# A change to a kernel

A Trainium2 kernel in Tile for eight cores. Each change is traced through the code before it is run; then its result is given, and at the end why.

## The inputs

From the reference program:

~~~python
kernel_name = 'mk_adj_resnorm_d2_adj_r2_6adcec'
_drawn_inputs = setup_float32
def setup_float32(seed: int=0):
    np.random.seed(seed)
    _w = jnp.asarray
    def _rec_inputs():
        import jax
        import jax.numpy as jnp
        _gk = jax.random.key(0)
        x = -0.0002928 + 1 * jax.random.normal(jax.random.fold_in(_gk, 1), (8192, 128), jnp.float32)
        _a = jax.random.bernoulli(jax.random.fold_in(_gk, 2), 0.000488281, (8192, 8192))
        _a = jnp.logical_or(_a, jnp.eye(8192, dtype=bool))
        _af = _a.astype(jnp.float32)
        _af = _af * jax.random.uniform(jax.random.fold_in(_gk, 3), (8192, 8192), jnp.float32, 0.05, 6.10351e-05)
        adj = _af
        return (x, adj)
    x, adj = _rec_inputs()
    def _L0_gnn_setup():
        import jax, jax.numpy as jnp
        import numpy as np
        N_NODES = 8192
        D_FEAT = 128
        key = jax.random.key(0)
        k1, k2, k3, k4 = jax.random.split(key, 4)
        X = jax.random.normal(k1, (N_NODES, D_FEAT), dtype=jnp.float32)
        A_hat = jax.random.uniform(k2, (N_NODES, N_NODES), dtype=jnp.float32) / N_NODES
        w = jax.random.uniform(k3, (N_NODES,), dtype=jnp.float32)
        W_agg = jax.random.normal(k4, (D_FEAT, D_FEAT), dtype=jnp.float32) / np.sqrt(D_FEAT)
        return {'X': X, 'A_hat': A_hat, 'w': w, 'W_agg': W_agg}
    _L0_gnn_all = _L0_gnn_setup()
    _L0_gnn_in = {k: v for k, v in _L0_gnn_all.items() if k in ('w', 'W_agg')}
    del _L0_gnn_all
    def _L1_gnn_setup():
        import jax, jax.numpy as jnp
        import numpy as np
        N = 8192
        F_IN = 128
        F_OUT = 128
        EPS = 0.0001
        key = jax.random.key(0)
        k1, k2, k3 = jax.random.split(key, 3)
        features = jax.random.normal(k1, (N, F_IN), dtype=jnp.float32)
        adj = jax.random.uniform(k2, (N, N), dtype=jnp.float32)
        limit = float(np.sqrt(6.0 / (F_IN + F_OUT)))
        weight = jax.random.uniform(k3, (F_IN, F_OUT), dtype=jnp.float32, minval=-limit, maxval=limit)
        return {'features': features, 'adj': adj, 'weight': weight}
    _L1_gnn_all = _L1_gnn_setup()
    _L1_gnn_in = {k: v for k, v in _L1_gnn_all.items() if k in ('weight',)}
    del _L1_gnn_all
    return {'x': x, 'adj': adj, 'L0_gnn_w': _L0_gnn_in['w'], 'L0_gnn_W_agg': _L0_gnn_in['W_agg'], 'L1_gnn_weight': _L1_gnn_in['weight']}
def setup_float32(seed=0):
    import zlib
    import numpy as np
    out = dict(_drawn_inputs(seed))
    spreads = {}
    factors = {}
    for name, (base, spread) in spreads.items():
        noise = np.random.default_rng([zlib.crc32(name.encode()), seed]).standard_normal(out[name].shape)
        drawn = base * np.exp(spread * noise) if base else spread * noise
        out[name] = jnp.asarray(drawn.astype(out[name].dtype))
    for name, factor in factors.items():
        out[name] = (out[name] * factor).astype(out[name].dtype)
    return out
def setup_inputs():
    return {k: jnp.asarray(v).astype(jnp.bfloat16) for k, v in setup_float32(0).items()}
~~~

## The kernel

This version passes the check below.

~~~python
from contextlib import ExitStack
import concourse.bass as bass
from concourse import mybir
from concourse.libnrt import PhysicalAddress, get_dma_mask_from_physical, logical_to_physical_core_id
F32 = mybir.dt.float32
BF16 = mybir.dt.bfloat16
ACTF = mybir.ActivationFunctionType
ALU = mybir.AluOpType
ENG = mybir.EngineType
NB = 4
NK = 8
NR = 8
P = 128
NSTAGE = 7
SPLIT = 48
XG = ((0, 2), (2, 5), (5, 8))
NG = len(XG)
NF = 2
ARRIVED = 3 * 16 + 4 * 8
def input_shard_spec():
    return {
        "adj": (("core_a", "core_b", "hbm"), None),
        "x": (("core_a", "core_b", "hbm"), None),
        "L0_gnn_w": (("core_a", "core_b", "hbm"),),
    }
class Plan:
    def __init__(self, ahead):
        self.tasks = {}
        self.ahead = ahead
    def add(self, name, eng, dur, deps=(), prio=0, lat=0.0, emit=None):
        self.tasks[name] = dict(eng=eng, dur=dur, deps=list(deps), prio=prio, lat=lat, emit=emit, n=len(self.tasks))
    def order(self):
        done, start, free = {}, {}, {}
        left = dict(self.tasks)
        while left:
            best = {}
            for name, t in left.items():
                if any(d not in done for d in t["deps"]):
                    continue
                ready = max([done[d] for d in t["deps"]], default=0.0)
                if t["eng"] == "dma" and t["prio"] and next(n for n in left if left[n]["eng"] == "dma" and left[n]["prio"]) != name:
                    continue
                best.setdefault(t["eng"], []).append((ready, name))
            pick = None
            for eng, c in best.items():
                f = free.get(eng, 0.0)
                s = max(f, min(r for r, _ in c))
                seen = s
                if eng in self.ahead:
                    urgent = [(left[n]["prio"], max(f, r)) for r, n in c if left[n]["prio"] <= 0 and r <= s + self.ahead[eng]]
                    if urgent:
                        seen = s = min(urgent)[1]
                    else:
                        seen = s + self.ahead[eng]
                name = min((n for r, n in c if r <= s), key=lambda n: (left[n]["prio"], left[n]["n"]))
                if pick is None or (seen, left[name]["n"]) < pick[:2]:
                    pick = (seen, left[name]["n"], name, s)
            name, s = pick[2:]
            t = left.pop(name)
            start[name] = s
            free[t["eng"]] = s + t["dur"]
            done[name] = s + t["dur"] + t["lat"]
        return sorted(start, key=lambda n: (start[n], self.tasks[n]["n"])), start
def kernel(tc, ins, outs):
    nc = tc.nc
    x, adj, wv, W0, W1 = (ins[k] for k in ("x", "adj", "L0_gnn_w", "L0_gnn_W_agg", "L1_gnn_weight"))
    out = outs[0]
    x_k = x[:, :].rearrange("(p e) d -> p (e d)", p=P, e=NK)
    w_k = wv[:].rearrange("(p e) -> p e", p=P, e=NK)
    a_k = adj[:, :].rearrange("(qq ii e) (r q c) -> e qq q ii r c", qq=4, ii=32, e=NK, r=NR, q=4, c=256)
    o_k = out[:, :].rearrange("(r p e) d -> p r e d", r=NR, p=P, e=NK)
    with ExitStack() as es:
        const = es.enter_context(tc.tile_pool(name="const", bufs=1))
        stage = es.enter_context(tc.tile_pool(name="stage", bufs=NSTAGE))
        work = es.enter_context(tc.tile_pool(name="work", bufs=2))
        ps0 = es.enter_context(tc.tile_pool(name="ps0", bufs=2, space=bass.MemoryType.PSUM))
        ps1 = es.enter_context(tc.tile_pool(name="ps1", bufs=1, space=bass.MemoryType.PSUM))
        psw = es.enter_context(tc.tile_pool(name="psw", bufs=2, space=bass.MemoryType.PSUM))
        Xs = const.tile([P, NR, NK, P], BF16, name="Xs")
        Xf = Xs[:].rearrange("p r e d -> p (r e d)")
        X1 = const.tile([P, NK, NR, P], BF16, name="X1")
        At = [const.tile([P, 32, 2, 4, 32], F32, name=f"At{b}") for b in range(NB)]
        w0 = const.tile([P, P], BF16, name="w0")
        w1 = const.tile([P, P], BF16, name="w1")
        w1l = const.tile([P, P], BF16, name="w1l")
        w1e = const.tile([P, P + 1], BF16, name="w1e")
        xo = const.tile([P, NK, P], BF16, name="xo")
        wl = const.tile([P, NK], BF16, name="wl")
        sg = const.tile([P, NK], F32, name="sg")
        sc = const.tile([P, NK], F32, name="sc")
        sel = const.tile([P, 1], F32, name="sel")
        eps = const.tile([P, 1], F32, name="eps")
        dmy = const.tile([P, 1], F32, name="dmy")
        wrm = const.tile([P, 4 * P], BF16, name="wrm")
        x1o = const.tile([P, NK, P], BF16, name="x1o")
        snd = [const.tile([P, P], BF16, name=f"snd{k}") for k in range(NK)]
        ones = const.tile([P, P], F32, name="ones")
        part = const.tile([P, P], F32, name="part")
        inv = const.tile([P, P], F32, name="inv")
        xe = const.tile([P, P], F32, name="xe")
        hc = const.tile([P, P], BF16, name="hc")
        osd = [const.tile([P, 2, P], BF16, name=f"osd{b}") for b in range(NB)]
        yp = [const.tile([P, P], BF16, name=f"yp{n}") for n in range(2)]
        acc1 = [ps1.tile([P, 2, P], F32, name=f"acc1_{k}") for k in range(NB)]
        nc.vector.memset(eps[:], 1e-5)
        nc.vector.memset(wrm[:], 0.0)
        nc.gpsimd.memset(ones[:], 1.0)
        for y in yp:
            nc.gpsimd.memset(y[:], 1.0)
        for k in range(NK):
            nc.gpsimd.memset(snd[k][:, P - 1:P], 1.0)
        nc.gpsimd.iota(sel[:], pattern=[[0, 1]], base=-(P - 1), channel_multiplier=1, allow_small_or_imprecise_dtypes=True)
        cc = es.enter_context(tc.collective(
            replica_groups=[list(range(8))], shared_outs=[X1[:], Xs[:]], sems=2 * NK + 1 + NG))
        es.enter_context(tc.manual_schedule(engines={ENG.PE, ENG.DVE, ENG.Activation, ENG.Pool}))
        def consts():
            nc.scalar.activation(sg[:], wl[:], ACTF.Sigmoid)
            nc.scalar.activation(dmy[:], eps[:], ACTF.Abs_reciprocal_sqrt)
            nc.vector.tensor_scalar(sc[:], sg[:], -1.0, 2.0, op0=ALU.mult, op1=ALU.add)
        def late_consts():
            nc.gpsimd.dma_start(out=w1[:], in_=W1[:, :])
            nc.gpsimd.dma_start(out=w1l[:], in_=W1[P - 1:P, :].broadcast_to([P, P]))
            nc.gpsimd.tensor_sub(w1e[:, :P], w1[:], w1l[:])
            nc.gpsimd.tensor_scalar(w1e[:, P:], sel[:], 0.0, None, op0=ALU.is_equal)
        def moving(b):
            return At[b][:].rearrange("p t c a i -> p t (c a i)").bitcast(BF16).rearrange("p t (i two) -> p t i two", two=2)
        T = {}
        def everywhere(sends):
            for arm in tc.SwitchCoreId([ENG.Pool]):
                me = arm.logical % NR
                for slot, src, sem in sends:
                    sides = {}
                    for r in range(NR):
                        phys = logical_to_physical_core_id(arm.logical - me + r, arm.node_id_4)
                        pa = PhysicalAddress.from_phys(phys, node_id=arm.node_id_4)
                        mask = get_dma_mask_from_physical(arm.pa.phys, phys)
                        sides.setdefault(mask, []).append(bass.Dst(slot(me)) if r == me else bass.Dst(
                            slot(me), rid=pa.rid, pnc=pa.pnc, write_sem=sem.sem))
                    for mask in sorted(sides):
                        cc.remote_dma_fused([bass.RemoteDMATransfer(
                            srcs=[bass.Src(src)], dsts=sides[mask], dma_engine_mask=mask)])
        def gather_x():
            xf = xo[:].rearrange("p e d -> p (e d)")
            nc.sync.dma_start(out=xf, in_=x_k)
            everywhere([(lambda me, e0=e0, e1=e1: Xf[:, (me * NK + e0) * P:(me * NK + e1) * P],
                         xf[:, e0 * P:e1 * P], cc.sems[2 * NK + 1 + g]) for g, (e0, e1) in enumerate(XG)])
            for g, (e0, e1) in enumerate(XG):
                cc.wait_inc(cc.sems[2 * NK + 1 + g], ARRIVED, acquire=[Xs[:, :, e0:e1]])
            nc.gpsimd.dma_start(out=wl[:], in_=w_k)
            nc.gpsimd.dma_start(out=w0[:], in_=W0[:, :])
        def load_a(k, qq):
            st = T["st", k, qq] = stage.tile([P, NR, 256], BF16, name="st")
            for q in range(4):
                nc.sync.dma_start(out=st[32 * q:32 * q + 32], in_=a_k[k, qq, q])
        def transpose(k, qq, h):
            nc.vector.transpose(
                At[k // 2][:, 16 * h:16 * h + 16, k % 2, qq].rearrange("p (r b) i -> p r b i", b=NB),
                T["st", k, qq][:, 4 * h:4 * h + 4].rearrange("p r c -> p (r c)").bitcast(F32).rearrange(
                    "p (r jj b) -> p r b jj", r=4, b=NB))
        def l0(k, h, steps):
            if ("acc", k) not in T:
                T["acc", k] = ps0.tile([P, 8, 64], F32, name="acc0")
            acc = T["acc", k]
            Ab = moving(k // 2)
            c0 = (k % 2) * P + 64 * h
            for r, e in steps:
                nc.tensor.matmul(acc[:, h], Xs[:, r, e], Ab[:, r * 4 + e // 2, c0:c0 + 64, e % 2],
                                 start=(r == 0 and e == 0 and h == 0),
                                 stop=(r == NR - 1 and e == NK - 1), skip_group_check=True)
        def copy0(k):
            y = T["y", k] = work.tile([P, P], BF16, name="y0")
            nc.scalar.copy(y[:], T["acc", k][:, 0:2].rearrange("p h i -> p (h i)"))
        def mmz0(k):
            z = T["z", k] = psw.tile([P, 4 * P], F32, name="z")
            nc.tensor.matmul(z[:, :P], T["y", k][:], w0[:], start=True, stop=True)
        def relu0(k):
            t = T["t", k] = work.tile([P, P], F32, name="t0")
            nc.scalar.activation(t[:], T["z", k][:, :P], ACTF.Relu, scale=sg[:, k:k + 1])
        def stats(h, key, p0=0, p1=P):
            tag = str(key[0])
            st = work.tile([P, 6], F32, name=f"bs{tag}")
            mv = work.tile([P, 2], F32, name=f"mv{tag}")
            nc.vector.bn_stats(st[p0:p1], h[p0:p1])
            nc.vector.bn_aggr(mv[p0:p1], st[p0:p1])
            T[key] = [h, mv]
        def root(key, p0=0, p1=P):
            rs = work.tile([P, 1], F32, name=f"rs{key[0]}")
            nc.scalar.activation(rs[p0:p1], T[key][1][p0:p1, 1:2], ACTF.Abs_reciprocal_sqrt, bias=eps[p0:p1])
            T[key].append(rs)
        def normal(eng, dst, w, key, p0=0, p1=P):
            h, mv, rs = T[key]
            eng.tensor_scalar(dst, h[p0:p1, :w], mv[p0:p1, 0:1], rs[p0:p1], op0=ALU.subtract, op1=ALU.mult)
        def ln0(k):
            h_ = work.tile([P, P], F32, name="h0")
            nc.vector.scalar_tensor_tensor(h_[:], xo[:, k], sc[:, k:k + 1], T["t", k][:], op0=ALU.mult, op1=ALU.add)
            stats(h_, (0, k))
        def exch(k):
            h_, mv, rs = T[0, k]
            if k < NF:
                everywhere([(lambda me: X1[:, k, me], snd[k][:], cc.sems[k])])
                inc = ARRIVED
            else:
                inc = cc.remote_dma_broadcast_einops(X1[:, k], snd[k][:], remote_sem=cc.sems[k], repeat="R p d -> S p R d")
            nc.gpsimd.tensor_scalar(x1o[:, k], h_[:], mv[:, 0:1], rs[:], op0=ALU.subtract, op1=ALU.mult)
            if k == NK - 1:
                nc.gpsimd.tensor_scalar(xe[:], x1o[:, k], 1e-4, None, op0=ALU.add)
            cc.wait_inc(cc.sems[k], inc, acquire=[X1[:, k]])
        A = lambda n, h: (n, acc1[n][:, h])
        pieces = [(i, 0, P, A(i % 4, i // 4)) for i in range(NK - 1)]
        pieces += [(NK - 1, SPLIT, P, A(3, 1)), (NK - 1, 0, SPLIT, A(1, 0))]
        NI = len(pieces)
        started = set()
        def columns(n):
            _, p0, p1, _ = pieces[n]
            return [(a, a + 64) for a in (0, 64)] if p1 - p0 == P else [(p0, p1)]
        def l1(k, n, a, z):
            i, p0, p1, (bank, acc) = pieces[n]
            Ab = moving(i // 2)
            c0 = (i % 2) * P
            bank = (bank, n == NI - 1)
            for r in range(NR):
                nc.tensor.matmul(acc[:, a:z], X1[:, k, r], Ab[:, r * 4 + k // 2, c0 + a:c0 + z, k % 2],
                                 start=bank not in started, stop=k == NK - 1 and r == NR - 1, skip_group_check=True)
                started.add(bank)
        def rowsum(j):
            c0 = (NK - 1) % 2 * P + 16 * j
            nc.vector.reduce_sum(part[:, 16 * j:16 * j + 16], moving(NB - 1)[:, :, c0:c0 + 16].rearrange(
                "p t i two -> p i t two"), axis=mybir.AxisListType.XY)
        def spread():
            T["sum"] = ps0.tile([P, 8, 64], F32, name="acc0")
            nc.tensor.matmul(T["sum"][:, 0:2].rearrange("p h i -> p (h i)"), ones[:], part[:], start=True, stop=True)
        def invert():
            nc.vector.reciprocal(inv[:], T["sum"][:, 0:2].rearrange("p h i -> p (h i)"))
        def scale1(n):
            _, p0, p1, (_, acc) = pieces[n]
            y = T["y1", n] = yp[n - NI]
            nc.vector.tensor_tensor(y[:, p0:p1], acc[:, p0:p1], inv[:, p0:p1], op=ALU.mult)
        def last1(n):
            p1 = pieces[n][2]
            h_ = work.tile([P, P], F32, name="h1")
            nc.vector.scalar_tensor_tensor(h_[:p1], T["z1", n][:p1, :P], 0.0, xe[:p1], op0=ALU.max, op1=ALU.add)
            stats(h_, (1, n), 0, p1)
        def centre(n):
            p1 = pieces[n][2]
            h, mv = T[1, n][:2]
            nc.vector.tensor_scalar(hc[:p1], h[:p1], mv[:p1, 0:1], None, op0=ALU.subtract)
        def finish(n, dst):
            p1 = pieces[n][2]
            nc.vector.tensor_scalar(dst, hc[:p1], T[1, n][2][:p1], None, op0=ALU.mult)
        def copy1(n):
            _, p0, p1, (_, acc) = pieces[n]
            y = T["y1", n] = work.tile([P, P], BF16, name="y1")
            nc.scalar.copy(y[:, p0:p1], acc[:, p0:p1])
        def mmz1(n):
            z = T["z1", n] = psw.tile([P, 4 * P], F32, name="z")
            nc.tensor.matmul(z[:, :P + 1], T["y1", n][:], w1e[:], start=True, stop=True)
        def recip1(n):
            p0, p1 = 0, pieces[n][2]
            rr = T["rr", n] = work.tile([P, 1], F32, name="rr")
            nc.vector.reciprocal(rr[p0:p1], T["z1", n][p0:p1, P:P + 1])
        def relu1(n):
            p0, p1 = 0, pieces[n][2]
            t = T["t1", n] = work.tile([P, P], F32, name="t1")
            z, rr = T["z1", n], T["rr", n]
            nc.scalar.activation(t[p0:p1], z[p0:p1, :P], ACTF.Relu, scale=rr[p0:p1])
        def ln1(n):
            i, p0, p1 = pieces[n][0], 0, pieces[n][2]
            h_ = work.tile([P, P], F32, name="h1")
            nc.vector.scalar_tensor_tensor(h_[p0:p1], T["t1", n][p0:p1], 1e-4, x1o[p0:p1, i], op0=ALU.add, op1=ALU.add)
            stats(h_, (1, n), p0, p1)
        def store(n):
            i, p0, p1, _ = pieces[n]
            b, c = i // 2, i % 2
            if b < NB - 1:
                if c == 0:
                    return
                Ost = Xf[:, 2048 * b:2048 * b + 2048].rearrange("p (r c d) -> p r c d", r=NR, c=2)
                inc = cc.remote_dma_broadcast_einops(Ost, osd[b][:], remote_sem=cc.sems[NK + n], repeat="R p c d -> S p R c d")
                cc.wait_inc(cc.sems[NK + n], inc, acquire=[Ost])
                nc.sync.dma_start(out=o_k[:, :, 2 * b:2 * b + 2].rearrange("p r e d -> p r (e d)"),
                                  in_=Ost.rearrange("p r c d -> p r (c d)"))
                return
            Ost = Xf[:, 2048 * b:2048 * b + 2048].rearrange("p (r c d) -> p r c d", r=NR, c=2)
            mine = Ost[p0:p1, :, c]
            inc = cc.remote_dma_broadcast_einops(mine, osd[b][p0:p1, c], remote_sem=cc.sems[NK + n], repeat="R p d -> S p R d")
            cc.wait_inc(cc.sems[NK + n], inc, acquire=[mine])
            if c == 1:
                for a, z in ((p0, p0 + 32), (p0 + 32, p1)):
                    nc.sync.dma_start(out=o_k[a:z, :, 2 * b:2 * b + 2].rearrange("p r e d -> p r (e d)"),
                                      in_=Ost[a:z].rearrange("p r c d -> p r (c d)"))
        def warm(n):
            for _ in range(n):
                nc.tensor.matmul(acc1[3][:].rearrange("p a i -> p (a i)"), wrm[:, :P], wrm[:, :2 * P], start=True, stop=True)
        gather_x()
        warm(52)
        pl = Plan({"dve": 0.45, "pe": 0.05})
        halves = [(k, qq) for k in range(NK) for qq in range(4)]
        loads = [("A", n) for n in range(32)]
        small = {}
        pl.add("start", "dma", 1.15 + 0.76)
        for g, (e0, e1) in enumerate(XG):
            pl.add(("X", g), "p2p", (4.5 if g == 0 else 0.0) + 1.2 * (e1 - e0))
        pl.add("own", "own", 3.5)
        for g in range(NG):
            pl.add(("S", g), "dma", 0.2 * (XG[g][1] - XG[g][0]), ["own"])
        for ld in loads:
            deps = [("T", ld[1] - NSTAGE, 1)] if ld[0] == "A" and ld[1] >= NSTAGE else []
            for q in range(3):
                pl.add(ld + (q,), "dma", 0.397 + small.get(ld, 0), deps, prio=1)
            emit = lambda kq=halves[ld[1]]: load_a(*kq)
            pl.add(ld, "dma", 0.397 + small.get(ld, 0), deps, prio=1, lat=1.0)
            pl.add(("I",) + ld, "sp", 0.1, deps, emit=emit)
        pl.add("C", "dve", 0.1, [("X", NG - 1)], emit=consts)
        pl.add("W", "pool", 2.0, [("x", 3)], emit=late_consts)
        for n, (k, qq) in enumerate(halves):
            for h in range(2):
                pl.add(("T", n, h), "dve", 0.61, [("A", n)], prio=1, lat=0.12, emit=lambda k=k, qq=qq, h=h: transpose(k, qq, h))
        for k in range(NK):
            for h in range(2):
                td = [("T", 4 * k + 2 * h + a, c) for c in range(2) for a in range(2)]
                if k < 2:
                    for g, (e0, e1) in enumerate(XG):
                        steps = [(r, e) for r in range(NR) for e in range(e0, e1)]
                        pl.add(("M", k, h, g), "pe", 0.265 * (e1 - e0), td + [("X", g)], prio=1,
                               emit=lambda k=k, h=h, steps=steps: l0(k, h, steps))
                else:
                    for c in range(2):
                        steps = [(r, e) for r in range(4 * c, 4 * c + 4) for e in range(NK)]
                        pl.add(("M", k, h, c), "pe", 1.06, td[:2 * c + 2], prio=1,
                               emit=lambda k=k, h=h, steps=steps: l0(k, h, steps))
            md = [m for m in pl.tasks if m[0] == "M" and m[1] == k]
            pl.add(("c0", k), "act", 0.36, md, lat=0.18, emit=lambda k=k: copy0(k))
            pl.add(("z0", k), "pe", 0.07, [("c0", k)], lat=0.2, emit=lambda k=k: mmz0(k))
            pl.add(("r0", k), "act", 0.25, [("z0", k), "C"], lat=0.2, emit=lambda k=k: relu0(k))
            pl.add(("n0", k), "dve", 0.8, [("r0", k)], lat=0.2, prio=1, emit=lambda k=k: ln0(k))
            pl.add(("q0", k), "act", 0.19, [("n0", k)], lat=0.14, emit=lambda k=k: root((0, k)))
            pl.add(("e0", k), "dve", 0.26, [("q0", k)], lat=0.0, prio=0 if k < NF else 1, emit=lambda k=k: normal(nc.vector, snd[k][:, :P - 1], P - 1, (0, k)))
            pl.add(("x", k), "pool", 0.1, [("e0", k)], lat=1.4, emit=lambda k=k: exch(k))
            pl.add(("d", k), "dma", 0.23 if k < NF else 0.73, [("x", k)], lat=2.2 if k < NF else 0.55, prio=0)
            for n, (i, p0, p1, _) in enumerate(pieces):
                for a, z in columns(n):
                    pl.add(("L", k, n, a), "pe", max(0.204, 0.00414 * (z - a)), [("d", k)] + [("T", 4 * i + c, 1) for c in range(a // 32, (z + 31) // 32)],
                           prio=2 + n + k / 100, emit=lambda k=k, n=n, a=a, z=z: l1(k, n, a, z))
        for j in range(8):
            pl.add(("R", j), "dve", 1.15, [("T", 4 * NK - 4 + j // 2, 1), ("e0", NK - 1)], lat=0.1, prio=1, emit=lambda j=j: rowsum(j))
        pl.add("sum", "pe", 0.3, [("R", j) for j in range(8)] + [("c0", NK - 2)], lat=0.2, prio=1, emit=spread)
        pl.add("inv", "dve", 0.9, ["sum"], lat=0.1, prio=1, emit=invert)
        for n, (i, p0, p1, _) in enumerate(pieces):
            cols, p0 = columns(n), 0
            dst = osd[i // 2][:p1, i % 2]
            zd = [("c1", n)] + ([("b1" if n < NI else "n1", n - 2)] if n >= 2 else [])
            ld = [("L", k, n, a) for k in range(NK) for a, _ in cols]
            if n < NI - 2:
                pl.add(("c1", n), "act", 0.36, ld, lat=0.18, emit=lambda n=n: copy1(n))
                pl.add(("z1", n), "pe", 0.07, zd, lat=0.1, emit=lambda n=n: mmz1(n))
                pl.add(("a1", n), "dve", 0.1, [("z1", n), "W"], lat=0.1, emit=lambda n=n: recip1(n))
                pl.add(("b1", n), "act", 0.25, [("a1", n)], lat=0.2, emit=lambda n=n: relu1(n))
                pl.add(("n1", n), "dve", 0.75, [("b1", n)], lat=0.2, emit=lambda n=n: ln1(n))
                pl.add(("q1", n), "act", 0.19, [("n1", n)], lat=0.14, emit=lambda n=n, p0=p0, p1=p1: root((1, n), p0, p1))
                pl.add(("e1", n), "dve", 0.26, [("q1", n)],
                       emit=lambda n=n, p0=p0, p1=p1, dst=dst: normal(nc.vector, dst, P, (1, n), p0, p1))
            else:
                pl.add(("c1", n), "dve", 0.2, ld + ["inv"], lat=0.18, emit=lambda n=n: scale1(n))
                pl.add(("z1", n), "pe", 0.07, zd, lat=0.2, emit=lambda n=n: mmz1(n))
                pl.add(("n1", n), "dve", 0.75, [("z1", n)], lat=0.12, emit=lambda n=n: last1(n))
                pl.add(("q1", n), "act", 0.19, [("n1", n)], lat=0.14, emit=lambda n=n, p0=p0, p1=p1: root((1, n), p0, p1))
                if n == NI - 1:
                    pl.add(("h1", n), "dve", 0.26, [("n1", n)], emit=lambda n=n: centre(n))
                    pl.add(("e1", n), "dve", 0.16, [("q1", n), ("h1", n)], emit=lambda n=n, dst=dst: finish(n, dst))
                else:
                    pl.add(("e1", n), "dve", 0.26, [("q1", n)],
                           emit=lambda n=n, p0=p0, p1=p1, dst=dst: normal(nc.vector, dst, P, (1, n), p0, p1))
            pl.add(("s", n), "pool", 0.1, [("e1", n)], lat=2.0, emit=lambda n=n: store(n))
        for t in ("c1", "z1", "n1", "q1", "h1", "e1"):
            pl.tasks[t, NI - 1]["prio"] = -1
        seq, start = pl.order()
        pe_free = None
        for name in seq:
            t = pl.tasks[name]
            if t["eng"] == "pe":
                if pe_free is not None and start[name] - pe_free > 1.0:
                    warm(int((start[name] - pe_free - 0.3) / 0.131))
                pe_free = start[name] + t["dur"]
            if pl.tasks[name]["emit"]:
                pl.tasks[name]["emit"]()
~~~

## The check

Each version is built for the chip and then run in the instruction-level simulator with its race detector on. The run must end, and the outputs must be finite and agree with the reference within bounds. A version can fail by a data race, a semaphore race, a deadlock, NaN or inf, wrong values, a read of memory that it has not written, or a refusal by the build. The simulator fills memory that was never written with NaN and refuses most reads of bytes that still belong to an earlier tile. Tile gives a tile its slot at its first write; tiles of one tag take their slots in the order in which the code first writes them, while other ready work may be reordered; a deadlock over slots is found when the kernel is built.

## Change 1, to the kernel above

~~~diff
--- before.py
+++ after.py
@@ -342,9 +342,9 @@
                     pl.add(("L", k, n, a), "pe", max(0.204, 0.00414 * (z - a)), [("d", k)] + [("T", 4 * i + c, 1) for c in range(a // 32, (z + 31) // 32)],
                            prio=2 + n + k / 100, emit=lambda k=k, n=n, a=a, z=z: l1(k, n, a, z))
         for j in range(8):
-            pl.add(("R", j), "dve", 1.15, [("T", 4 * NK - 4 + j // 2, 1), ("e0", NK - 1)], lat=0.1, prio=1, emit=lambda j=j: rowsum(j))
-        pl.add("sum", "pe", 0.3, [("R", j) for j in range(8)] + [("c0", NK - 2)], lat=0.2, prio=1, emit=spread)
-        pl.add("inv", "dve", 0.9, ["sum"], lat=0.1, prio=1, emit=invert)
+            pl.add(("R", j), "dve", 1.15, [("T", 4 * NK - 4 + j // 2, 1), ("e0", NK - 1)], lat=0.1, emit=lambda j=j: rowsum(j))
+        pl.add("sum", "pe", 0.3, [("R", j) for j in range(8)] + [("c0", NK - 2)], lat=0.2, emit=spread)
+        pl.add("inv", "dve", 0.9, ["sum"], lat=0.1, emit=invert)
         for n, (i, p0, p1, _) in enumerate(pieces):
             cols, p0 = columns(n), 0
             dst = osd[i // 2][:p1, i % 2]
~~~

### Trace

1. The only hunk edits three `pl.add` lines. `("R", j)` for j = 0..7 (rowsum into `part`, DVE), `"sum"` (PE, PSUM tag `acc0`) and `"inv"` (DVE, `inv`) lose `prio=1` and take the default `prio=0`. No buffer, shape, semaphore or operand changes. What changes is the order from `Plan.order()`, which `manual_schedule` fixes on PE, DVE, Activation and Pool.

2. Does any consumer now come before its producer? `order` skips a task while `any(d not in done ...)`. R waits for `("T", 28 + j // 2, 1)` and `("e0", 7)`, `"sum"` for all R, `"inv"` for `"sum"`, and c1(7) and c1(8) for `"inv"`. `part`, `T["sum"]` and `inv` are therefore still written before they are read.

3. Does `spread` take a live `acc0` slot? Tag `acc0` has bufs=2 and tiles k = 0..7; the sum is the ninth, in the slot of k = 6. Its deps include c0(6), and R follows e0(7), hence c0(7). The old readers precede it, so PSUM closes.

4. DVE order. The selector takes the minimum of `(prio, n)` among ready tasks. R is added before every `a1`, `n1` and `e1`, so its n is smaller, and the priority is now equal. From the end of e0(7) all eight R are ready (T(31) precedes M(7), which precedes e0(7)). Eight times 1.15 is 9.2 us in which R wins every pick. Only piece 8's tasks have prio -1, and those wait for `inv`. So a1(0), and with it b1(0), comes no sooner than about 9.3 us after e0(7).

5. What does Activation emit in that window? x(7) costs 0.1 + 1.4 and d(7) 0.73 + 0.55, so L(7, n) opens 2.8 us after e0(7). `c1(n)` depends on `ld` only. L priority is `2 + n + k / 100`, so low pieces complete first, about 0.53 us per (k, n).

6. How many pieces have k < 7 done by then? Loads take 32 × 1.59 = 51 us plus about 8 us of sends and start, so M(7) ends near 62 and e0(7) near 65. L opens near 22. Up to 62, PE has 40 us minus M(2..7), about 25, leaving near 15; another 5 to 6 us follow until d(7) near 67.8. That makes about 38 pairs; pieces 0..4 need 35. L(7,0)..L(7,4) then take 2.65 us, and c1(4) becomes ready near 70.5. The last R ends near 74.2 and b1(0) follows after that. These times are hand estimates, with a margin of some 4 us.

7. Is c1(4) ahead of b1(0) harmless? `copy1` does `work.tile([P, P], BF16, name="y1")` with bufs=2. c1(0) takes slot 0, c1(1) slot 1, c1(2) slot 0 after z1(0), c1(3) slot 1 after z1(1). z1(0) and z1(1) have no b1 dependency, so those pass. c1(4) needs slot 0 back from y1(2), whose reader is `mmz1(2)`.

8. When can mmz1(2) run? Its plan dep is `("b1", n - 2)`, that is b1(0), and its tile `z` (bufs=2 in `psw`) needs the slot of z1(0), which relu1(0) reads as b1(0). So z1(2) waits for b1(0). On Activation b1(0) stands behind c1(4). `manual_schedule` fixes the order on Activation, so b1(0) cannot overtake.

9. The cycle is c1(4) → release of y1(2) → mmz1(2) → release of z1(0) → relu1(0) → behind c1(4) on Activation. The plan models no `y1` slot edge, so the selector cannot avoid it. With the old `prio=1`, a1(0) outranked R as soon as z1(0) was done, and b1(0) kept ahead of c1(4).

10. Other places: `h1` and `mv1` with bufs=2 rely on e1(n-2) before n1(n); at equal priority the lower n favours that, and it is not needed for the finding. The warm matmuls into `acc1[3]` depend on planned PE gaps over 1.0 us, and a backlog of L leaves none before piece 3's bank is used.

11. Weighing: no race, value or space fault appears. The slot cycle over `y1` and `z` follows from the emitted order; the one uncertainty is the estimate that c1(4) is planned before b1(0). The forecast is a deadlock, found when the kernel is built.

Verdict before the run: it deadlocks (chance of passing: 13 in 100).

### Result

The version deadlocked.

~~~text
concourse.bass_interp.DeadlockException: Deadlock detected!
Tile y1_7465 (needed by I-7466, InstTensorCopy from kernel.py::253) is waiting for a slot of tag 'y1' (without tag= or offset=, a tile's tag is its name) of pool 'work' (bufs=2); all of that tag's slots are held by y1_7420, y1_7447.
Tile z_7595 (needed by I-7596, InstMatmult from kernel.py::256) is waiting for a slot of tag 'z' (without tag= or offset=, a tile's tag is its name) of pool 'psw' (bufs=2); all of that tag's slots are held by z_7400, z_7418.
If the tiles on a line above must be live at the same time, raise bufs= for their tag or give some of them another tag.
Core 0, ins I-7567, InstTensorCopy from kernel.py::253 deadlocked waiting for instruction I-7466, InstTensorCopy from kernel.py::253 to start in instruction I-7567
Core 0, ins I-7583, InstActivation from kernel.py::265 deadlocked waiting for instruction I-7567, InstTensorCopy from kernel.py::253 to start in instruction I-7583
Core 0, ins I-7593, InstActivation from kernel.py::265 deadlocked waiting for instruction I-7583, InstActivation from kernel.py::265 to start in instruction I-7593
Core 0, ins I-7597, InstMatmult from kernel.py::222 deadlocked waiting for instruction I-7596, InstMatmult from kernel.py::256 to start in instruction I-7597
Core 0, ins I-7598, InstMatmult from kernel.py::222 deadlocked waiting for instruction I-7597, InstMatmult from kernel.py::222 to start in instruction I-7598
Core 0, ins I-7599, InstMatmult from kernel.py::222 deadlocked waiting for instruction I-7598, InstMatmult from kernel.py::222 to start in instruction I-7599
Core 0, ins I-7603, InstMatmult from kernel.py::222 deadlocked waiting for instruction I-7602, InstMatmult fro
~~~

## Why change 1 failed

Another version passed the same check. Against the failing version:

~~~diff
--- before.py
+++ after.py
@@ -342,7 +342,7 @@
                     pl.add(("L", k, n, a), "pe", max(0.204, 0.00414 * (z - a)), [("d", k)] + [("T", 4 * i + c, 1) for c in range(a // 32, (z + 31) // 32)],
                            prio=2 + n + k / 100, emit=lambda k=k, n=n, a=a, z=z: l1(k, n, a, z))
         for j in range(8):
-            pl.add(("R", j), "dve", 1.15, [("T", 4 * NK - 4 + j // 2, 1), ("e0", NK - 1)], lat=0.1, emit=lambda j=j: rowsum(j))
+            pl.add(("R", j), "dve", 1.15, [("T", 4 * NK - 4 + j // 2, 1)], lat=0.1, prio=2, emit=lambda j=j: rowsum(j))
         pl.add("sum", "pe", 0.3, [("R", j) for j in range(8)] + [("c0", NK - 2)], lat=0.2, emit=spread)
         pl.add("inv", "dve", 0.9, ["sum"], lat=0.1, emit=invert)
         for n, (i, p0, p1, _) in enumerate(pieces):
~~~

The cause is in the code; the message shows the cycle. Without `prio=1`, each `("R", j)` has priority 0, equal to `("a1", n)`, and a smaller `n`, since the R loop comes first. From the end of `("e0", 7)` all eight are ready, and 8 × 1.15 = 9.2 us of `rowsum` precede `a1(0)` on DVE. For n < 7, `c1(n)` needs no DVE result later than `("e0", 7)`, so later copies are planned before `relu1(0)`, which needs `a1(0)`.

In the message `z_7400` and `z_7418` are likely pieces 0 and 1, `y1_7420` and `y1_7447` pieces 2 and 3. `I-7466` (`copy1(4)`) wants a third `y1` slot. Activation keeps emission order: `I-7567` waits on it, `relu1` `I-7583` on that, `I-7593` on that. `mmz1(2)`, `I-7596`, would free `y1_7420`, but `z_7595` needs a `z` slot that only those relus release. The `y1` edge is absent from the plan.

In the repair `prio=2` puts `a1` ahead of R. Dropping `("e0", NK - 1)` lets R run after its transpose, in idle DVE time. `"sum"` and `"inv"` keep priority 0. This cures the printed order. The plan still has no `y1` edge, so other durations could bring the cycle back (not run). The passing kernel's `prio=1` on R protected the same `copy1` and `mmz1` lines.

On a chip. The build stops while the instructions are being ordered, so no program exists and nothing reaches a chip.

The trace in hindsight. No step that the verdict rests on is false. Steps 4 and 7 to 9 decided it: R ahead of `a1(0)`, two `y1` slots, two `z` slots, and Activation order. The message confirms the cycle of step 9, and has one more copy in it, `I-7567`, likely `copy1(5)`, so the relu came later than the single copy that the trace needed.

Step 6 is an estimate by hand. Recounted, 4 × 0.397 × 32 is 50.8 us, 6 × 4.24 is 25.4 us, and 5 × 0.53 is 2.65 us. The result settles its open doubt, that `c1(4)` is planned before `b1(0)`.

Step 10's words "leaves none before piece 3's bank is used" rest on a guess about planned gaps. They also look at the wrong side: a `warm` before that bank's first `l1` matmul is harmless, while one after it, with `start=True` over all of `acc1[3]`, would overwrite the sums. The build stopped first, so this is not run here.

To carry over. When a planner's priority is raised for long work on one engine, check which short task on that engine gates a slot's reader, and whether another engine's in-order queue can then place a slot-hungry write of a two-slot tag ahead of that reader.
